# A change to a kernel

A Trainium2 kernel in raw Bass. Each change is traced through the code before it is run; then its result is given, and at the end why.

## The inputs

The reference program's inputs, by name, type and shape:

~~~text
r_dense_x: float32 [2048, 128]
ids: int32 [2048, 26]
tbl_0: float32 [1250, 128]
tbl_1: float32 [125000, 128]
tbl_2: float32 [1000, 128]
tbl_3: float32 [1000, 128]
tbl_4: float32 [12500, 128]
tbl_5: float32 [1250, 128]
tbl_6: float32 [12500, 128]
tbl_7: float32 [12500, 128]
tbl_8: float32 [1250, 128]
tbl_9: float32 [1250, 128]
tbl_10: float32 [12500, 128]
tbl_11: float32 [12500, 128]
tbl_12: float32 [1250, 128]
tbl_13: float32 [12500, 128]
tbl_14: float32 [1000, 128]
tbl_15: float32 [1000, 128]
tbl_16: float32 [12500, 128]
tbl_17: float32 [1000, 128]
tbl_18: float32 [12500, 128]
tbl_19: float32 [1250, 128]
tbl_20: float32 [1250, 128]
tbl_21: float32 [1250, 128]
tbl_22: float32 [1000, 128]
tbl_23: float32 [1000, 128]
tbl_24: float32 [1250, 128]
tbl_25: float32 [1000, 128]
W_top1: float32 [479, 512]
b_top1: float32 [512]
W_top2: float32 [512, 256]
b_top2: float32 [256]
W_top3: float32 [256, 1]
~~~

## The kernel

This version passes the check below.

~~~python
from contextlib import ExitStack
import numpy as np
import concourse.bass as bass
from concourse import mybir
F32 = mybir.dt.float32
F32R = mybir.dt.float32r
I32 = mybir.dt.int32
ALU = mybir.AluOpType
ACT = mybir.ActivationFunctionType
P = 128
D = 128
TABLES = 26
F = TABLES + 1
HID1, HID2 = 512, 256
HALF = 2 * P
TILES, HALVES = 16, 8
VROWS, SPRAYED = 125, 112
CHUNKS = [8] * 8
KEPT = len(CHUNKS)
CHUNK_AT = [sum(CHUNKS[:n]) for n in range(KEPT + 1)]
UNIT = 2
UNITS = CHUNK_AT[KEPT] // UNIT
HOTS = 10
IDS = 3
PAIRS = (KEPT + 1) // 2
PAIR = [range(2 * p, min(2 * p + 2, KEPT)) for p in range(PAIRS)]
WHOLE_FIRST = 4
SPLIT_AT = {n: i for i, n in enumerate([*range(WHOLE_FIRST, KEPT), *range(WHOLE_FIRST)])}
SIZES = sorted(set(CHUNKS))
ROW_NO_AT = {n: sum(SIZES[:i]) for i, n in enumerate(SIZES)}
GATHERED = TABLES - KEPT
GROUPS = [range(f, min(f + 4, GATHERED)) for f in range(0, GATHERED, 4)]
TURNS = len(GROUPS)
ROWS = GATHERED + 12
FEATS = 2
FOUR = 4 * F
BATCH = 8
BATCHES = 4
GROUPED = P // 4
FROM_ROW = (0, 0, 0, 64)
PLACE = (0, 1, 2, 0)
PLACES = 3
WIDTH = 3
RECTS = [(3, 5), (6, 8), (9, 11), (12, 14), (15, 18), (18, 20), (21, 24), (24, 26), (1, 2)]
RECT_AT = [sum(x[1] for x in RECTS[:n]) for n in range(len(RECTS))]
ZP_CHUNKS = 4
PACK = 16 * 4 * len(RECTS)
PACKS = [(i, j) for i in range(len(RECTS)) for j in range(4)]
LAST_BY_SP, LAST_BY_ACT, LAST_BY_POOL = PACKS[:17], PACKS[17:30], PACKS[30:]
OUTS = 7
def feat_turns():
    order = [("ids", 0, n) for n in range(PAIRS)]
    for n in range(PAIRS):
        order += [("pair", 0, n), ("tile", 0, n)]
    order += [("tile", 0, PAIRS), ("ids", 1, 0), ("ids", 1, 1)]
    for t in range(1, TILES):
        h = t // 2
        if t % 2 == 0:
            order += [("tile", t, 0), ("pair", h, 2), ("tile", t, 1), ("ids", h + 1, 0), ("ids", h + 1, 1),
                      ("pair", h, 3), ("tile", t, 2), ("tile", t, 3), ("tile", t, 4)]
        elif h + 1 < HALVES:
            order += [("tile", t, 0), ("tile", t, 1), ("ids", h + 1, 2), ("pair", h + 1, 0), ("tile", t, 2),
                      ("ids", h + 1, 3), ("pair", h + 1, 1), ("tile", t, 3), ("tile", t, 4)]
        else:
            order += [("tile", t, n) for n in range(TURNS)]
    return {x: n for n, x in enumerate(x for x in order if x[0] == "tile" or x[1] < HALVES)}
FEAT_AT = feat_turns()
def units_before(h, n):
    return UNITS * h + CHUNK_AT[n] // UNIT
def row_at(t, f):
    return (GATHERED * t + f) % ROWS
def turns_before(t, f):
    x = GATHERED * t + f - ROWS
    return 0 if x < 0 else TURNS * (x // GATHERED) + x % GATHERED // 4 + 1
def bass_dlrm_tower(nc, dense_t, ids_gathered, ids_kept, gathered, kept, w1, b1, w2, b2, w3, out):
    with ExitStack() as ctx:
        def sb(name, shape, dt=F32):
            return ctx.enter_context(nc.sbuf_tensor(name, shape, dt))
        def lo(name, shape):
            at = (nc.sbuf_base + 31) // 32 * 32
            part = ctx.enter_context(nc.sbuf_tensor(name, shape, F32R, align_bytes=32))
            return part, nc.alloc_sbuf_tensor_at(f"{name}_before", shape, F32, offset=at)
        def pb(name, shape):
            return ctx.enter_context(nc.psum_tensor(name, shape, F32))
        def sem(name):
            return ctx.enter_context(nc.semaphore(name))
        ident, ident_r = sb("ident", [P, P]), sb("ident_r", [P, PAIRS], F32R)
        row_int, row_no = sb("row_int", [P, sum(SIZES)], I32), sb("row_no", [P, sum(SIZES)])
        table_hi = sb("table_hi", [VROWS, CHUNK_AT[KEPT], D], F32R)
        table_lo, table = lo("table_lo", [VROWS, CHUNK_AT[KEPT], D])
        ids_now = sb("ids_now", [P, TILES, GATHERED], I32)
        rows = sb("rows", [P, ROWS, D])
        at = (nc.sbuf_base + 31) // 32 * 32
        ids_few_no = ctx.enter_context(nc.sbuf_tensor("ids_few_no", [P, 2, HALF], F32R, align_bytes=32))
        ids_few = nc.alloc_sbuf_tensor_at("ids_few", [PAIRS, 2, HALF], I32, offset=at)
        ids_all = sb("ids_all", [P, IDS, 2, HALF])
        hot = sb("hot", [P, HOTS, UNIT, HALF], F32R)
        dense = sb("dense", [P, HALF])
        feat = [sb(f"feat{i}", [P, P * F]) for i in range(FEATS)]
        stage = sb("stage", [P, KEPT, P])
        z = sb("z", [P, 2 * PLACES, TABLES, GROUPED])
        zp_hi = sb("zp_hi", [P, 8, ZP_CHUNKS, GROUPED], F32R)
        zp_lo, zp = zip(*[lo(f"zp_lo{i}", [P, 8, ZP_CHUNKS, GROUPED]) for i in range(2)])
        w1_hi = sb("w1_hi", [P, ZP_CHUNKS, HID1], F32R)
        w1_lo, w1_sb = lo("w1_lo", [P, ZP_CHUNKS, HID1])
        w2_hi = sb("w2_hi", [P, HID1 // P, HID2], F32R)
        w2_lo, w2_sb = lo("w2_lo", [P, HID1 // P, HID2])
        w3_sb = sb("w3_sb", [P, HID2 // P])
        b1_sb = sb("b1_sb", [P, HID1 // P])
        b2_sb = sb("b2_sb", [P, HID2 // P])
        hid1_hi = sb("hid1_hi", [P, HID1 // P, HALF], F32R)
        hid1_lo, hid1 = lo("hid1_lo", [P, HID1 // P, HALF])
        hid2 = sb("hid2", [P, HID2 // P, HALF])
        y = hid2[0:1, 0, :]
        ps_feat = [pb(f"ps_feat{i}", [P, 512]) for i in range(2)]
        ps_gram = [pb(f"ps_gram{i}", [P, BATCH, P]) for i in range(2)]
        ps_mlp = [pb(f"ps_mlp{i}", [P, 512]) for i in range(2)]
        constants_set = sem("constants_set")
        ident_ready = sem("ident_ready")
        row_no_ready = sem("row_no_ready")
        weights_landed = sem("weights_landed")
        biases_landed = sem("biases_landed")
        weights_hi, weights_split = sem("weights_hi"), sem("weights_split")
        table_landed = [sem(f"table_landed{n}") for n in range(KEPT)]
        hi_ready, lo_ready = sem("hi_ready"), sem("lo_ready")
        ids_landed = sem("ids_landed")
        rows_landed = [[sem(f"rows_landed{i}_{n}") for n in range(TURNS)] for i in range(2)]
        ids_few_landed, ids_few_ready = sem("ids_few_landed"), sem("ids_few_ready")
        ids_spread = sem("ids_spread")
        dense_landed, dense_put = sem("dense_landed"), sem("dense_put")
        hot_built, hot_free = sem("hot_built"), sem("hot_free")
        turned, emptied = sem("turned"), sem("emptied")
        unstaged = sem("unstaged")
        gram_done = sem("gram_done")
        z_by_act, z_by_dve = sem("z_by_act"), sem("z_by_dve")
        packed = [sem(f"packed{i}") for i in range(2)]
        packed_by_pool = sem("packed_by_pool")
        packed_dense = [sem(f"packed_dense{i}") for i in range(2)]
        zp_hi_ready, zp_lo_ready = sem("zp_hi_ready"), sem("zp_lo_ready")
        hid1_hi_ready, hid1_lo_ready = sem("hid1_hi_ready"), sem("hid1_lo_ready")
        mlp_done, mlp_copied = sem("mlp_done"), sem("mlp_copied")
        y_written = sem("y_written")
        last_gram = ps_gram[0][:].rearrange("p (i a) b -> p i (a b)", i=2)
        block = ctx.enter_context(nc.Block())
        def mlp_bank(at):
            n = at - OUTS * (HALVES - 1)
            return ps_feat[n] if n in (0, 1) else last_gram[:, n - 2, :] if n in (2, 3) else ps_mlp[at % 2]
        def feature(t, first, stop):
            return feat[t % FEATS][:].rearrange("d (c j f) -> d f j c", j=4, f=F)[:, first:stop, :, :]
        def by_group(x):
            return x.rearrange("d f (j c) -> d f j c", j=4)
        def load_table(eng, n):
            x = kept[n].rearrange("(p c) d -> p (c d)", c=CHUNKS[n])
            for rows_of in (slice(0, SPRAYED), slice(SPRAYED, VROWS)):
                eng.dma_start(table[rows_of, CHUNK_AT[n]:CHUNK_AT[n + 1], :].rearrange("p c d -> p (c d)"),
                              x[rows_of, :]).then_inc(table_landed[n], 16)
        def pack_rects(eng, t, rects, done=None):
            h = t // 2
            eng.wait_ge(z_by_dve, BATCHES // 2 * (t + 1) + (t == TILES - 1))
            eng.wait_ge(z_by_act, BATCHES // 2 * (t + 1))
            for i, j in rects:
                (g, height), at = RECTS[i], RECT_AT[i]
                eng.dma_start(zp[h % 2][at:at + height, 4 * (t % 2) + j, 0:WIDTH, :],
                              z[F * j:F * j + height, PLACES * (t % 2) + PLACE[j], g - 1:g - 1 + WIDTH, :]
                              ).then_inc(done or packed[t % 2], 16)
        @block.sync
        def _(sp):
            def load_ids(h):
                if h > 0:
                    sp.wait_ge(ids_spread, PAIRS * h)
                else:
                    sp.wait_ge(constants_set, 2)
                sp.dma_start(ids_few[:], ids_kept[:, h * HALF:(h + 1) * HALF].rearrange("(p k) s -> p k s", k=2)
                             ).then_inc(ids_few_landed, 16)
            def load_dense(h):
                if h > 0:
                    sp.wait_ge(dense_put, 2 * h)
                sp.dma_start(dense[:], dense_t[:, h * HALF:(h + 1) * HALF]).then_inc(dense_landed, 16)
            def pack(t):
                h = t // 2
                if t % 2 == 0:
                    if h >= 2:
                        sp.wait_ge(mlp_done, OUTS * (h - 2) + HID1 // P)
                    sp.dma_start(zp[h % 2][:, :, ZP_CHUNKS - 1, :], dense_t[:, h * HALF:(h + 1) * HALF].rearrange(
                        "d (j c) -> d j c", c=GROUPED)).then_inc(packed_dense[h % 2], 16)
                pack_rects(sp, t, PACKS if t < TILES - 1 else LAST_BY_SP)
            load_ids(0)
            for n in range(KEPT):
                load_table(sp, n)
            load_dense(0)
            load_ids(1)
            sp.dma_start(w1_sb[:], w1).then_inc(weights_landed, 16)
            sp.dma_start(w2_sb[:], w2.rearrange("(k p) m -> p k m", p=P)).then_inc(weights_landed, 16)
            sp.dma_start(w3_sb[:], w3).then_inc(biases_landed, 16)
            sp.dma_start(b1_sb[:], b1).then_inc(biases_landed, 16)
            sp.dma_start(b2_sb[:], b2).then_inc(biases_landed, 16)
            load_dense(1)
            for t in range(2, TILES + 2):
                h = t // 2
                more = h + 1 < HALVES
                if t % 2 == 0 and more:
                    load_ids(h + 1)
                pack(t - 2)
                if t % 2 == 1 and more:
                    load_dense(h + 1)
        @block.gpsimd
        def _(pool):
            for n in SIZES:
                nc.gpsimd.iota(row_int[:, ROW_NO_AT[n]:ROW_NO_AT[n] + n], [[1, n]], base=0, channel_multiplier=n
                               ).then_inc(row_no_ready, 1)
            pool.wait_ge(constants_set, 1)
            nc.gpsimd.affine_select(out=ident[:], in_=ident[:], compare_op=ALU.not_equal, fill=1.0, base=0,
                                    pattern=[[-1, P]], channel_multiplier=1).then_inc(ident_ready, 1)
            pool.wait_ge(ids_landed, 16)
            for t in range(TILES):
                for n, group in enumerate(GROUPS):
                    if turns_before(t, group.stop - 1) > 0:
                        pool.wait_ge(turned, turns_before(t, group.stop - 1))
                    for f in group:
                        nc.gpsimd.indirect_dma_start(
                            rows[:, row_at(t, f), :], None, gathered[f],
                            bass.IndirectOffsetOnAxis(ap=ids_now[:, t, f:f + 1], axis=0),
                        ).then_inc(rows_landed[t % 2][n], 16)
            pack_rects(pool, TILES - 1, LAST_BY_POOL, packed_by_pool)
        @block.tensor
        def _(pe):
            def bank_free(at):
                if at >= 2:
                    pe.wait_ge(emptied, at - 1)
            def turn(t, n):
                at = FEAT_AT["tile", t, n]
                pe.wait_ge(rows_landed[t % 2][n], 16 * len(GROUPS[n]) * (t // 2 + 1))
                bank_free(at)
                for k, f in enumerate(GROUPS[n]):
                    mm = nc.tensor.transpose(ps_feat[at % 2][:, k * P:(k + 1) * P], rows[:, row_at(t, f), :], ident[:])
                mm.then_inc(turned, 1)
            def spread_ids(h, p):
                if h >= HALVES:
                    return
                at = FEAT_AT["ids", h, p]
                if p == 0:
                    pe.wait_ge(ids_few_ready, h + 1)
                bank_free(at)
                nc.tensor.matmul(ps_feat[at % 2][:], ident_r[:, p:p + 1].broadcast_to([P, P]),
                                 ids_few_no[:].rearrange("p k s -> p (k s)"), start=True, stop=True).then_inc(ids_spread, 1)
            def look_up(h, p):
                if h >= HALVES:
                    return
                at = FEAT_AT["pair", h, p]
                bank_free(at)
                for k, n in enumerate(PAIR[p]):
                    result = ps_feat[at % 2][:, k * HALF:(k + 1) * HALF]
                    whole = h == 0 and n < WHOLE_FIRST
                    if whole:
                        pe.wait_ge(table_landed[n], 16 * 2)
                    elif h <= 1:
                        pe.wait_ge(lo_ready, SPLIT_AT[n] + 1)
                    for i in range(CHUNKS[n] // UNIT):
                        u = units_before(h, n) + i
                        pe.wait_ge(hot_built, u + 1)
                        for c in range(UNIT):
                            ch = UNIT * i + c
                            first, last = ch == 0, ch == CHUNKS[n] - 1
                            columns = hot[0:VROWS, u % HOTS, c, :]
                            if whole:
                                mm = nc.tensor.matmul(result, table[:, CHUNK_AT[n] + ch, :], columns.bitcast(F32),
                                                      start=first, stop=last)
                            else:
                                nc.tensor.matmul(result, table_hi[:, CHUNK_AT[n] + ch, :], columns,
                                                 start=first, stop=False)
                                mm = nc.tensor.matmul(result, table_lo[:, CHUNK_AT[n] + ch, :], columns,
                                                      start=False, stop=last)
                        mm.then_inc(hot_free, 1)
            def products(t, b):
                x = feat[t % FEATS]
                if b == 0:
                    pe.wait_ge(emptied, max(FEAT_AT["tile", t, TURNS - 1], FEAT_AT["pair", t // 2, PAIRS - 1]) + 1)
                    pe.wait_ge(dense_put, t + 1)
                    if t % 2 == 1:
                        pe.wait_ge(unstaged, t // 2 + 1)
                at = BATCHES * t + b
                if at >= 2:
                    pe.wait_ge([z_by_dve, z_by_act][at % 2], at // 2)
                for c in range(BATCH):
                    four = x[:, FOUR * (BATCH * b + c):FOUR * (BATCH * b + c + 1)]
                    mm = nc.tensor.matmul(ps_gram[at % 2][0:FOUR, c, 0:FOUR], four, four, start=True, stop=True)
                mm.then_inc(gram_done, 1)
            def chunk(x, c):
                return x[:, :, c, :] if len(x.shape) == 4 else x[:, c, :]
            def split_matmuls(at, w_hi, w_lo, x_hi, x_lo, n):
                if at >= 2:
                    pe.wait_ge(mlp_copied, at - 1)
                for c in range(ZP_CHUNKS):
                    for k, (w, x) in enumerate([(w_hi, x_hi), (w_hi, x_lo), (w_lo, x_hi)]):
                        mm = nc.tensor.matmul(ps_mlp[at % 2][:, 0:HALF], w[:, c, n * P:(n + 1) * P], chunk(x, c),
                                              start=(c == 0 and k == 0), stop=(c == ZP_CHUNKS - 1 and k == 2))
                mm.then_inc(mlp_done, 1)
            def three(at, w_hi, w_lo, x_hi, x_lo, n, c, first, last):
                for k, (w, x) in enumerate([(w_hi, x_hi), (w_hi, x_lo), (w_lo, x_hi)]):
                    mm = nc.tensor.matmul(mlp_bank(at)[:, 0:HALF], w[:, c, n * P:(n + 1) * P], chunk(x, c),
                                          start=(first and k == 0), stop=(last and k == 2))
                return mm
            def last_layer1_dense():
                h = HALVES - 1
                pe.wait_ge(zp_lo_ready, h + 1)
                pe.wait_ge(emptied, len(FEAT_AT))
                for n in range(HID1 // P):
                    if n == 2:
                        pe.wait_ge(z_by_dve, BATCHES // 2 * TILES)
                    three(OUTS * h + n, w1_hi, w1_lo, zp_hi, zp_lo[h % 2], n, ZP_CHUNKS - 1, True, False)
            def last_layer1():
                h = HALVES - 1
                pe.wait_ge(zp_lo_ready, h + 3)
                for n in range(HID1 // P):
                    for c in range(ZP_CHUNKS - 1):
                        mm = three(OUTS * h + n, w1_hi, w1_lo, zp_hi, zp_lo[h % 2], n, c, False, c == ZP_CHUNKS - 2)
                    mm.then_inc(mlp_done, 1)
            def last_layer2():
                h = HALVES - 1
                at = OUTS * h + HID1 // P
                for c in range(HID1 // P):
                    pe.wait_ge(hid1_lo_ready, HID1 // P * h + c + 1)
                    if c == 0:
                        pe.wait_ge(mlp_copied, OUTS * h)
                    for n in range(HID2 // P):
                        mm = three(at + n, w2_hi, w2_lo, hid1_hi, hid1_lo, n, c, c == 0, c == HID1 // P - 1)
                        if c == HID1 // P - 1:
                            mm.then_inc(mlp_done, 1)
            def layer1(h, n):
                if h < 0:
                    return
                if n == 0:
                    pe.wait_ge(zp_lo_ready, h + 1)
                    if h == 0:
                        pe.wait_ge(weights_split, 2)
                split_matmuls(OUTS * h + n, w1_hi, w1_lo, zp_hi, zp_lo[h % 2], n)
            def layer2(h, n):
                if h < 0:
                    return
                if n == 0:
                    pe.wait_ge(hid1_lo_ready, HID1 // P * (h + 1))
                split_matmuls(OUTS * h + HID1 // P + n, w2_hi, w2_lo, hid1_hi, hid1_lo, n)
            def layer3(h):
                if h < 0:
                    return
                if h == 0:
                    pe.wait_ge(biases_landed, 16 * 3)
                at = OUTS * h + OUTS - 1
                pe.wait_ge(mlp_copied, at)
                for c in range(HID2 // P):
                    mm = nc.tensor.matmul(mlp_bank(at)[0:1, 0:HALF], w3_sb[:, c:c + 1], hid2[:, c, :],
                                          start=(c == 0), stop=(c == HID2 // P - 1))
                mm.then_inc(mlp_done, 1)
            def even(t):
                h = t // 2
                products(t - 1, 0)
                turn(t, 0)
                products(t - 1, 1)
                look_up(h, 2)
                turn(t, 1)
                products(t - 1, 2)
                spread_ids(h + 1, 0)
                products(t - 1, 3)
                spread_ids(h + 1, 1)
                look_up(h, 3)
                turn(t, 2)
                layer2(h - 3, 0)
                turn(t, 3)
                turn(t, 4)
                layer2(h - 3, 1)
            def odd(t):
                h = t // 2
                products(t - 1, 0)
                turn(t, 0)
                products(t - 1, 1)
                layer3(h - 3)
                turn(t, 1)
                products(t - 1, 2)
                spread_ids(h + 1, 2)
                products(t - 1, 3)
                look_up(h + 1, 0)
                turn(t, 2)
                layer1(h - 2, 0)
                spread_ids(h + 1, 3)
                layer1(h - 2, 1)
                look_up(h + 1, 1)
                turn(t, 3)
                layer1(h - 2, 2)
                turn(t, 4)
                layer1(h - 2, 3)
            def last_odd(t):
                h = t // 2
                products(t - 1, 0)
                turn(t, 0)
                products(t - 1, 1)
                layer3(h - 3)
                turn(t, 1)
                layer1(h - 2, 0)
                products(t - 1, 2)
                layer1(h - 2, 1)
                layer1(h - 2, 2)
                turn(t, 2)
                layer1(h - 2, 3)
                products(t - 1, 3)
                layer2(h - 2, 0)
                layer2(h - 2, 1)
                turn(t, 3)
                layer3(h - 2)
                layer1(h - 1, 0)
                layer1(h - 1, 1)
                turn(t, 4)
                layer1(h - 1, 2)
            pe.wait_ge(ident_ready, 2)
            for p in range(PAIRS):
                spread_ids(0, p)
            for n in range(PAIRS):
                look_up(0, n)
                turn(0, n)
            turn(0, PAIRS)
            spread_ids(1, 0)
            spread_ids(1, 1)
            odd(1)
            for t in range(2, TILES - 2, 2):
                even(t)
                odd(t + 1)
            even(TILES - 2)
            last_odd(TILES - 1)
            for b in range(BATCHES):
                products(TILES - 1, b)
            h = HALVES - 2
            layer1(h, 3)
            last_layer1_dense()
            layer2(h, 0)
            layer2(h, 1)
            layer3(h)
            last_layer1()
            last_layer2()
            layer3(h + 1)
        def copy_products(eng, copy, done, t, b, groups=range(BATCH)):
            at = BATCHES * t + b
            eng.wait_ge(gram_done, at + 1)
            if t >= 2 and b < 2:
                eng.wait_ge(packed[t % 2], PACK * (t // 2))
            first, stop = groups[0], groups[-1] + 1
            for j in range(4):
                rows_of = slice(FROM_ROW[j], F * (j + 1))
                op = copy(z[rows_of, PLACES * (t % 2) + PLACE[j], :, BATCH * b + first:BATCH * b + stop],
                          ps_gram[at % 2][rows_of, first:stop, F * j + 1:F * (j + 1)].rearrange("p c g -> p g c"))
            op.then_inc(done, 1)
        @block.scalar
        def _(act):
            copy = nc.scalar.copy
            def empty_turn(t, n):
                at = FEAT_AT["tile", t, n]
                act.wait_ge(turned, TURNS * t + n + 1)
                if t >= FEATS and n == 0:
                    act.wait_ge(gram_done, BATCHES * (t - FEATS + 1))
                group = GROUPS[n]
                copy(feature(t, group.start, group.stop),
                     by_group(ps_feat[at % 2][:, 0:P * len(group)].rearrange("d (f s) -> d f s", s=P))
                     ).then_inc(emptied, 1)
            def empty_pair(h, p):
                if h >= HALVES:
                    return
                at = FEAT_AT["pair", h, p]
                first, stop = PAIR[p].start, PAIR[p].stop
                act.wait_ge(hot_free, units_before(h, stop))
                found = ps_feat[at % 2][:, 0:HALF * len(PAIR[p])].rearrange("d (f s) -> d f s", s=HALF)
                if p == 0 and h >= 1:
                    act.wait_ge(gram_done, BATCHES * (2 * h - 1))
                copy(feature(2 * h, GATHERED + first, GATHERED + stop), by_group(found[:, :, 0:P]))
                if p == 0 and h >= 1:
                    act.wait_ge(unstaged, h)
                copy(stage[:, first:stop, :], found[:, :, P:HALF]).then_inc(emptied, 1)
            def number_ids(h):
                if h >= HALVES:
                    return
                act.wait_ge(ids_few_landed, 16 * (h + 1))
                copy(ids_few_no[0:PAIRS, :, :], ids_few[:]).then_inc(ids_few_ready, 1)
            def empty_ids(h, p):
                if h >= HALVES:
                    return
                at, no = FEAT_AT["ids", h, p], PAIRS * h + p
                act.wait_ge(ids_spread, no + 1)
                if no >= IDS:
                    old = no - IDS
                    act.wait_ge(hot_built, units_before(old // PAIRS, PAIR[old % PAIRS].stop))
                copy(ids_all[:, no % IDS, :, :].rearrange("p k s -> p (k s)"), ps_feat[at % 2][:]).then_inc(emptied, 1)
            def unstage(t):
                act.wait_ge(emptied, FEAT_AT["pair", t // 2, PAIRS - 1] + 1)
                if t >= FEATS:
                    act.wait_ge(gram_done, BATCHES * (t - FEATS + 1))
                copy(feature(t, GATHERED, TABLES), by_group(stage[:])).then_inc(unstaged, 1)
            def take(t, b, groups=range(BATCH)):
                copy_products(act, copy, z_by_act, t, b, groups)
            def zp_packed(t):
                by_pool = 16 * len(LAST_BY_POOL) if t == TILES - 1 else 0
                act.wait_ge(packed[t % 2], PACK * (t // 2 + 1) - by_pool)
                if by_pool > 0:
                    act.wait_ge(packed_by_pool, by_pool)
            def split_zp(h, chunks=slice(0, ZP_CHUNKS), js=slice(0, 8)):
                copy(zp_hi[:, js, chunks, :], zp[h % 2][:, js, chunks, :]).then_inc(zp_hi_ready, 1)
            def split_half(h):
                if h < 0:
                    return
                if h >= 1:
                    act.wait_ge(mlp_done, OUTS * (h - 1) + HID1 // P)
                zp_packed(2 * h)
                zp_packed(2 * h + 1)
                act.wait_ge(packed_dense[h % 2], 16 * (h // 2 + 1))
                split_zp(h)
            def result1(h, n):
                if h < 0:
                    return
                at = OUTS * h + n
                if n == 0 and h == 0:
                    act.wait_ge(biases_landed, 16 * 3)
                act.wait_ge(mlp_done, at + 1)
                nc.scalar.activation(hid1[:, n, :], mlp_bank(at)[:, 0:HALF], ACT.Relu,
                                     bias=b1_sb[:, n:n + 1]).then_inc(mlp_copied, 1)
                act.wait_ge(mlp_copied, at + 1)
                copy(hid1_hi[:, n, :], hid1[:, n, :]).then_inc(hid1_hi_ready, 1)
            def result2(h, n):
                if h < 0:
                    return
                at = OUTS * h + HID1 // P + n
                act.wait_ge(mlp_done, at + 1)
                if n == 0 and h > 0:
                    act.wait_ge(y_written, 16 * h)
                nc.scalar.activation(hid2[:, n, :], mlp_bank(at)[:, 0:HALF], ACT.Relu,
                                     bias=b2_sb[:, n:n + 1]).then_inc(mlp_copied, 1)
            def store_y(h):
                if h < 0:
                    return
                at = OUTS * h + OUTS - 1
                act.wait_ge(mlp_done, at + 1)
                copy(y, mlp_bank(at)[0:1, 0:HALF]).then_inc(mlp_copied, 1)
                act.wait_ge(mlp_copied, at + 1)
                act.dma_start(out[h * HALF:(h + 1) * HALF, :].rearrange("b o -> o b"), y).then_inc(y_written, 16)
            def even(t):
                h = t // 2
                empty_turn(t, 0)
                take(t - 1, 1)
                number_ids(h + 1)
                empty_pair(h, 2)
                empty_turn(t, 1)
                empty_ids(h + 1, 0)
                take(t - 1, 3)
                empty_ids(h + 1, 1)
                split_half(h - 2)
                empty_pair(h, 3)
                empty_turn(t, 2)
                result2(h - 3, 0)
                empty_turn(t, 3)
                empty_turn(t, 4)
                result2(h - 3, 1)
            def odd(t):
                h = t // 2
                empty_turn(t, 0)
                take(t - 1, 1)
                store_y(h - 3)
                empty_turn(t, 1)
                empty_ids(h + 1, 2)
                take(t - 1, 3)
                unstage(t)
                empty_pair(h + 1, 0)
                empty_turn(t, 2)
                result1(h - 2, 0)
                empty_ids(h + 1, 3)
                result1(h - 2, 1)
                empty_pair(h + 1, 1)
                empty_turn(t, 3)
                result1(h - 2, 2)
                empty_turn(t, 4)
                result1(h - 2, 3)
            def last_odd(t):
                h = t // 2
                empty_turn(t, 0)
                take(t - 1, 1)
                store_y(h - 3)
                empty_turn(t, 1)
                unstage(t)
                result1(h - 2, 0)
                result1(h - 2, 1)
                result1(h - 2, 2)
                empty_turn(t, 2)
                result1(h - 2, 3)
                split_half(h - 1)
                take(t - 1, 3)
                result2(h - 2, 0)
                result2(h - 2, 1)
                empty_turn(t, 3)
                store_y(h - 2)
                result1(h - 1, 0)
                result1(h - 1, 1)
                empty_turn(t, 4)
                result1(h - 1, 2)
            def split_table(n):
                act.wait_ge(table_landed[n], 16 * 2)
                chunks = slice(CHUNK_AT[n], CHUNK_AT[n + 1])
                copy(table_hi[:, chunks, :], table[:, chunks, :]).then_inc(hi_ready, 1)
            act.dma_start(ids_now[:].rearrange("p t f -> p (t f)"), ids_gathered).then_inc(ids_landed, 16)
            number_ids(0)
            for p in range(PAIRS):
                empty_ids(0, p)
            empty_pair(0, 0)
            empty_turn(0, 0)
            for n in (4, 5, 6):
                split_table(n)
            empty_pair(0, 1)
            empty_turn(0, 1)
            for n in (7, 0, 1):
                split_table(n)
            empty_pair(0, 2)
            empty_turn(0, 2)
            number_ids(1)
            for n in (2, 3):
                split_table(n)
            empty_pair(0, 3)
            empty_turn(0, 3)
            empty_turn(0, 4)
            empty_ids(1, 0)
            empty_ids(1, 1)
            odd(1)
            for t in range(2, TILES - 2, 2):
                even(t)
                if t == 2:
                    act.wait_ge(weights_landed, 16 * 2)
                    copy(w1_hi[:], w1_sb[:]).then_inc(weights_hi, 1)
                    copy(w2_hi[:], w2_sb[:]).then_inc(weights_hi, 1)
                odd(t + 1)
            even(TILES - 2)
            last_odd(TILES - 1)
            h = HALVES - 2
            take(TILES - 1, 1)
            take(TILES - 1, 3, range(BATCH // 2))
            act.wait_ge(packed_dense[(h + 1) % 2], 16 * ((h + 1) // 2 + 1))
            act.wait_ge(mlp_done, OUTS * h + HID1 // P)
            split_zp(h + 1, slice(ZP_CHUNKS - 1, ZP_CHUNKS))
            result1(h, 3)
            pack_rects(act, TILES - 1, LAST_BY_ACT)
            result2(h, 0)
            zp_packed(TILES - 2)
            split_zp(h + 1, slice(0, ZP_CHUNKS - 1), slice(0, 4))
            result2(h, 1)
            zp_packed(TILES - 1)
            split_zp(h + 1, slice(0, ZP_CHUNKS - 1), slice(4, 8))
            store_y(h)
            for n in range(HID1 // P):
                result1(h + 1, n)
            result2(h + 1, 0)
            result2(h + 1, 1)
            store_y(h + 1)
            act.wait_ge(y_written, 16 * HALVES)
        @block.vector
        def _(dve):
            copy = nc.vector.tensor_copy
            def rest(lo, x, hi):
                return nc.vector.tensor_tensor(lo, x, hi.bitcast(F32), ALU.subtract)
            def build(h, p):
                if h >= HALVES:
                    return
                dve.wait_ge(emptied, FEAT_AT["ids", h, p] + 1)
                ids = ids_all[:, (PAIRS * h + p) % IDS, :, :]
                for k, n in enumerate(PAIR[p]):
                    no = ROW_NO_AT[CHUNKS[n]]
                    for i in range(CHUNKS[n] // UNIT):
                        u = units_before(h, n) + i
                        if u >= HOTS:
                            dve.wait_ge(hot_free, u - HOTS + 1)
                        for c in range(UNIT):
                            op = nc.vector.tensor_scalar(hot[0:VROWS, u % HOTS, c, :], ids[0:VROWS, k, :],
                                                         row_no[0:VROWS, no + UNIT * i + c:no + UNIT * i + c + 1], None,
                                                         ALU.is_equal)
                        op.then_inc(hot_built, 1)
            def put_dense(t):
                dve.wait_ge(dense_landed, 16 * (t // 2 + 1))
                if t >= FEATS:
                    dve.wait_ge(gram_done, BATCHES * (t - FEATS + 1))
                copy(feature(t, TABLES, F)[:, 0, :, :],
                     dense[:, P * (t % 2):P * (t % 2 + 1)].rearrange("d (j c) -> d j c", j=4)).then_inc(dense_put, 1)
            def take(t, b, groups=range(BATCH)):
                copy_products(dve, copy, z_by_dve, t, b, groups)
            def rest_zp(h, part=0, chunks=slice(0, ZP_CHUNKS), js=slice(0, 8)):
                if h < 0:
                    return
                dve.wait_ge(zp_hi_ready, h + part + 1)
                rest(zp_lo[h % 2][:, js, chunks, :], zp[h % 2][:, js, chunks, :], zp_hi[:, js, chunks, :]
                     ).then_inc(zp_lo_ready, 1)
            def rest_hid1(h, n):
                if h < 0:
                    return
                dve.wait_ge(hid1_hi_ready, HID1 // P * h + n + 1)
                rest(hid1_lo[:, n, :], hid1[:, n, :], hid1_hi[:, n, :]).then_inc(hid1_lo_ready, 1)
            def even(t):
                h = t // 2
                take(t - 1, 0)
                rest_hid1(h - 3, 3)
                build(h, 3)
                take(t - 1, 2)
                put_dense(t)
                build(h + 1, 0)
                rest_zp(h - 2)
            def odd(t):
                h = t // 2
                take(t - 1, 0)
                take(t - 1, 2)
                put_dense(t)
                build(h + 1, 1)
                rest_hid1(h - 2, 0)
                rest_hid1(h - 2, 1)
                build(h + 1, 2)
                rest_hid1(h - 2, 2)
            def last_odd(t):
                h = t // 2
                take(t - 1, 0)
                put_dense(t)
                rest_hid1(h - 2, 0)
                take(t - 1, 2)
                for n in range(1, HID1 // P):
                    rest_hid1(h - 2, n)
                rest_zp(h - 1)
                for n in range(3):
                    rest_hid1(h - 1, n)
            def split_table(n):
                dve.wait_ge(hi_ready, SPLIT_AT[n] + 1)
                if n < WHOLE_FIRST:
                    dve.wait_ge(hot_free, units_before(0, n + 1))
                chunks = slice(CHUNK_AT[n], CHUNK_AT[n + 1])
                rest(table_lo[:, chunks, :], table[:, chunks, :], table_hi[:, chunks, :]).then_inc(lo_ready, 1)
            nc.vector.memset(ident[:], 0.0).then_inc(constants_set, 1)
            nc.vector.memset(ids_few_no[:].bitcast(F32), 0.0).then_inc(constants_set, 1)
            dve.wait_ge(row_no_ready, len(SIZES))
            copy(row_no[:], row_int[:]).then_inc(row_no_ready, 1)
            dve.wait_ge(ident_ready, 1)
            copy(ident_r[:], ident[:, 0:PAIRS]).then_inc(ident_ready, 1)
            dve.wait_ge(row_no_ready, len(SIZES) + 1)
            build(0, 0)
            build(0, 1)
            build(0, 2)
            for n in range(WHOLE_FIRST, KEPT):
                split_table(n)
            put_dense(0)
            build(0, 3)
            split_table(0)
            split_table(1)
            take(0, 0)
            split_table(2)
            build(1, 0)
            split_table(3)
            take(0, 2)
            put_dense(1)
            build(1, 1)
            build(1, 2)
            for t in range(2, TILES - 2, 2):
                even(t)
                if t == 2:
                    dve.wait_ge(weights_hi, 2)
                    rest(w1_lo[:], w1_sb[:], w1_hi[:]).then_inc(weights_split, 1)
                    rest(w2_lo[:], w2_sb[:], w2_hi[:]).then_inc(weights_split, 1)
                odd(t + 1)
            even(TILES - 2)
            last_odd(TILES - 1)
            h = HALVES - 2
            take(TILES - 1, 0)
            take(TILES - 1, 2)
            take(TILES - 1, 3, range(BATCH // 2, BATCH))
            rest_zp(h + 1, 0, slice(ZP_CHUNKS - 1, ZP_CHUNKS))
            rest_hid1(h, 3)
            rest_zp(h + 1, 1, slice(0, ZP_CHUNKS - 1), slice(0, 4))
            rest_zp(h + 1, 2, slice(0, ZP_CHUNKS - 1), slice(4, 8))
            for n in range(HID1 // P):
                rest_hid1(h + 1, n)
def lay_out_w1(w1, order):
    w = np.zeros((P, ZP_CHUNKS, w1.shape[1]), w1.dtype)
    i, j = np.triu_indices(F, k=1)
    row = np.full((F, F), -1)
    row[i, j] = row[j, i] = np.arange(len(i))
    done = set()
    for (first, height), at in zip(RECTS, RECT_AT):
        for c in range(WIDTH):
            g = first + c
            if g in done:
                continue
            done.add(g)
            n = min(g, height)
            w[at:at + n, c] = w1[row[order[:n], order[g]]]
    w[:, ZP_CHUNKS - 1] = w1[len(i):]
    return w
def kernel(**inputs):
    import concourse.bacc as bacc
    from concourse.bass_utils import run_bass_kernel_spmd
    x = {k: np.asarray(v) for k, v in inputs.items()}
    tables = [x[f"tbl_{f}"] for f in range(TABLES)]
    kept = sorted(range(TABLES), key=lambda f: len(tables[f]))[:KEPT]
    gathered = [f for f in range(TABLES) if f not in kept]
    order = np.array(gathered + kept + [TABLES])
    arrays = {"in_dense_t": np.ascontiguousarray(x["r_dense_x"].T)}
    arrays["in_ids_gathered"] = np.ascontiguousarray(
        x["ids"][:, gathered].reshape(TILES, P, GATHERED).transpose(1, 0, 2).reshape(P, TILES * GATHERED))
    arrays["in_ids_kept"] = np.ascontiguousarray(x["ids"][:, kept].T)
    for f in range(TABLES):
        arrays[f"in_tbl_{f}"] = tables[f]
    arrays["in_w1"] = lay_out_w1(x["W_top1"], order)
    arrays["in_b1"] = np.ascontiguousarray(x["b_top1"].reshape(-1, P).T)
    arrays["in_w2"] = x["W_top2"]
    arrays["in_b2"] = np.ascontiguousarray(x["b_top2"].reshape(-1, P).T)
    arrays["in_w3"] = np.ascontiguousarray(x["W_top3"].reshape(-1, P).T)
    nc = bacc.Bacc("TRN2", target_bir_lowering=False, num_devices=1)
    aps = {k: nc.dram_tensor(k, a.shape, mybir.dt.from_np(a.dtype), kind="ExternalInput").ap()
           for k, a in arrays.items()}
    out = nc.dram_tensor("out_y", (x["ids"].shape[0], 1), F32, kind="ExternalOutput").ap()
    bass_dlrm_tower(nc, aps["in_dense_t"], aps["in_ids_gathered"], aps["in_ids_kept"],
                    [aps[f"in_tbl_{f}"] for f in gathered], [aps[f"in_tbl_{f}"] for f in kept],
                    aps["in_w1"], aps["in_b1"], aps["in_w2"], aps["in_b2"], aps["in_w3"], out)
    r = run_bass_kernel_spmd(nc, [arrays], core_ids=[0])
    return r.results[0]["out_y"]
~~~

## The check

Each version is built for the chip and then run in the instruction-level simulator with its race detector on. The run must end, and the outputs must be finite and agree with the reference within bounds. A version can fail by a data race, a semaphore race, a deadlock, NaN or inf, wrong values, a read of memory that it has not written, or a refusal by the build. The simulator fills memory that was never written with NaN and refuses most reads of bytes that still belong to an earlier tile.

## Change 1, to the kernel above

~~~diff
--- before.py
+++ after.py
@@ -15,13 +15,13 @@
 HALF = 2 * P
 TILES, HALVES = 16, 8
 VROWS, SPRAYED = 125, 112
-CHUNKS = [8] * 8
+CHUNKS = [8] * 8 + [10]
 KEPT = len(CHUNKS)
 CHUNK_AT = [sum(CHUNKS[:n]) for n in range(KEPT + 1)]
 UNIT = 2
 UNITS = CHUNK_AT[KEPT] // UNIT
-HOTS = 10
-IDS = 3
+HOTS = 8
+IDS = 2
 PAIRS = (KEPT + 1) // 2
 PAIR = [range(2 * p, min(2 * p + 2, KEPT)) for p in range(PAIRS)]
 WHOLE_FIRST = 4
@@ -31,7 +31,7 @@
 GATHERED = TABLES - KEPT
 GROUPS = [range(f, min(f + 4, GATHERED)) for f in range(0, GATHERED, 4)]
 TURNS = len(GROUPS)
-ROWS = GATHERED + 12
+ROWS = GATHERED + 6
 FEATS = 2
 FOUR = 4 * F
 BATCH = 8
@@ -49,18 +49,19 @@
 LAST_BY_SP, LAST_BY_ACT, LAST_BY_POOL = PACKS[:17], PACKS[17:30], PACKS[30:]
 OUTS = 7
 def feat_turns():
-    order = [("ids", 0, n) for n in range(PAIRS)]
+    order = [("ids", 0, 0), ("ids", 0, 1)]
     for n in range(PAIRS):
         order += [("pair", 0, n), ("tile", 0, n)]
-    order += [("tile", 0, PAIRS), ("ids", 1, 0), ("ids", 1, 1)]
+        order += [("ids", 0, n + 2)] if n + 2 < PAIRS else [("ids", 1, 0)] if n + 2 == PAIRS else []
+    order += [("ids", 1, 1), ("ids", 1, 2)]
     for t in range(1, TILES):
         h = t // 2
         if t % 2 == 0:
-            order += [("tile", t, 0), ("pair", h, 2), ("tile", t, 1), ("ids", h + 1, 0), ("ids", h + 1, 1),
-                      ("pair", h, 3), ("tile", t, 2), ("tile", t, 3), ("tile", t, 4)]
+            order += [("tile", t, 0), ("pair", h, 2), ("tile", t, 1), ("ids", h + 1, 0), ("pair", h, 3),
+                      ("ids", h + 1, 1), ("tile", t, 2), ("pair", h, 4), ("tile", t, 3), ("ids", h + 1, 2), ("tile", t, 4)]
         elif h + 1 < HALVES:
-            order += [("tile", t, 0), ("tile", t, 1), ("ids", h + 1, 2), ("pair", h + 1, 0), ("tile", t, 2),
-                      ("ids", h + 1, 3), ("pair", h + 1, 1), ("tile", t, 3), ("tile", t, 4)]
+            order += [("tile", t, 0), ("tile", t, 1), ("pair", h + 1, 0), ("ids", h + 1, 3), ("tile", t, 2),
+                      ("pair", h + 1, 1), ("tile", t, 3), ("ids", h + 1, 4), ("tile", t, 4)]
         else:
             order += [("tile", t, n) for n in range(TURNS)]
     return {x: n for n, x in enumerate(x for x in order if x[0] == "tile" or x[1] < HALVES)}
@@ -170,8 +171,10 @@
                     sp.wait_ge(ids_spread, PAIRS * h)
                 else:
                     sp.wait_ge(constants_set, 2)
-                sp.dma_start(ids_few[:], ids_kept[:, h * HALF:(h + 1) * HALF].rearrange("(p k) s -> p k s", k=2)
+                at = slice(h * HALF, (h + 1) * HALF)
+                sp.dma_start(ids_few[0:PAIRS - 1, :, :], ids_kept[0:KEPT - 1, at].rearrange("(p k) s -> p k s", k=2)
                              ).then_inc(ids_few_landed, 16)
+                sp.dma_start(ids_few[PAIRS - 1:PAIRS, 0, :], ids_kept[KEPT - 1:KEPT, at]).then_inc(ids_few_landed, 16)
             def load_dense(h):
                 if h > 0:
                     sp.wait_ge(dense_put, 2 * h)
@@ -188,12 +191,12 @@
             for n in range(KEPT):
                 load_table(sp, n)
             load_dense(0)
-            load_ids(1)
             sp.dma_start(w1_sb[:], w1).then_inc(weights_landed, 16)
             sp.dma_start(w2_sb[:], w2.rearrange("(k p) m -> p k m", p=P)).then_inc(weights_landed, 16)
             sp.dma_start(w3_sb[:], w3).then_inc(biases_landed, 16)
             sp.dma_start(b1_sb[:], b1).then_inc(biases_landed, 16)
             sp.dma_start(b2_sb[:], b2).then_inc(biases_landed, 16)
+            load_ids(1)
             load_dense(1)
             for t in range(2, TILES + 2):
                 h = t // 2
@@ -241,8 +244,10 @@
                 if p == 0:
                     pe.wait_ge(ids_few_ready, h + 1)
                 bank_free(at)
-                nc.tensor.matmul(ps_feat[at % 2][:], ident_r[:, p:p + 1].broadcast_to([P, P]),
-                                 ids_few_no[:].rearrange("p k s -> p (k s)"), start=True, stop=True).then_inc(ids_spread, 1)
+                n = len(PAIR[p])
+                nc.tensor.matmul(ps_feat[at % 2][:, 0:HALF * n], ident_r[:, p:p + 1].broadcast_to([P, P]),
+                                 ids_few_no[:, 0:n, :].rearrange("p k s -> p (k s)"), start=True, stop=True
+                                 ).then_inc(ids_spread, 1)
             def look_up(h, p):
                 if h >= HALVES:
                     return
@@ -360,12 +365,14 @@
                 turn(t, 1)
                 products(t - 1, 2)
                 spread_ids(h + 1, 0)
+                look_up(h, 3)
+                spread_ids(h + 1, 1)
+                layer2(h - 3, 0)
+                turn(t, 2)
+                look_up(h, 4)
+                turn(t, 3)
                 products(t - 1, 3)
-                spread_ids(h + 1, 1)
-                look_up(h, 3)
-                turn(t, 2)
-                layer2(h - 3, 0)
-                turn(t, 3)
+                spread_ids(h + 1, 2)
                 turn(t, 4)
                 layer2(h - 3, 1)
             def odd(t):
@@ -376,16 +383,16 @@
                 layer3(h - 3)
                 turn(t, 1)
                 products(t - 1, 2)
-                spread_ids(h + 1, 2)
+                look_up(h + 1, 0)
                 products(t - 1, 3)
-                look_up(h + 1, 0)
+                spread_ids(h + 1, 3)
+                layer1(h - 2, 0)
                 turn(t, 2)
-                layer1(h - 2, 0)
-                spread_ids(h + 1, 3)
                 layer1(h - 2, 1)
                 look_up(h + 1, 1)
                 turn(t, 3)
                 layer1(h - 2, 2)
+                spread_ids(h + 1, 4)
                 turn(t, 4)
                 layer1(h - 2, 3)
             def last_odd(t):
@@ -411,14 +418,17 @@
                 turn(t, 4)
                 layer1(h - 1, 2)
             pe.wait_ge(ident_ready, 2)
-            for p in range(PAIRS):
-                spread_ids(0, p)
+            spread_ids(0, 0)
+            spread_ids(0, 1)
             for n in range(PAIRS):
                 look_up(0, n)
                 turn(0, n)
-            turn(0, PAIRS)
-            spread_ids(1, 0)
+                if n + 2 < PAIRS:
+                    spread_ids(0, n + 2)
+                elif n + 2 == PAIRS:
+                    spread_ids(1, 0)
             spread_ids(1, 1)
+            spread_ids(1, 2)
             odd(1)
             for t in range(2, TILES - 2, 2):
                 even(t)
@@ -475,7 +485,7 @@
             def number_ids(h):
                 if h >= HALVES:
                     return
-                act.wait_ge(ids_few_landed, 16 * (h + 1))
+                act.wait_ge(ids_few_landed, 16 * 2 * (h + 1))
                 copy(ids_few_no[0:PAIRS, :, :], ids_few[:]).then_inc(ids_few_ready, 1)
             def empty_ids(h, p):
                 if h >= HALVES:
@@ -485,7 +495,9 @@
                 if no >= IDS:
                     old = no - IDS
                     act.wait_ge(hot_built, units_before(old // PAIRS, PAIR[old % PAIRS].stop))
-                copy(ids_all[:, no % IDS, :, :].rearrange("p k s -> p (k s)"), ps_feat[at % 2][:]).then_inc(emptied, 1)
+                n = len(PAIR[p])
+                copy(ids_all[:, no % IDS, 0:n, :].rearrange("p k s -> p (k s)"), ps_feat[at % 2][:, 0:HALF * n]
+                     ).then_inc(emptied, 1)
             def unstage(t):
                 act.wait_ge(emptied, FEAT_AT["pair", t // 2, PAIRS - 1] + 1)
                 if t >= FEATS:
@@ -545,13 +557,15 @@
                 empty_pair(h, 2)
                 empty_turn(t, 1)
                 empty_ids(h + 1, 0)
+                empty_pair(h, 3)
+                empty_ids(h + 1, 1)
+                result2(h - 3, 0)
+                empty_turn(t, 2)
+                split_half(h - 2)
+                empty_pair(h, 4)
+                empty_turn(t, 3)
                 take(t - 1, 3)
-                empty_ids(h + 1, 1)
-                split_half(h - 2)
-                empty_pair(h, 3)
-                empty_turn(t, 2)
-                result2(h - 3, 0)
-                empty_turn(t, 3)
+                empty_ids(h + 1, 2)
                 empty_turn(t, 4)
                 result2(h - 3, 1)
             def odd(t):
@@ -560,17 +574,17 @@
                 take(t - 1, 1)
                 store_y(h - 3)
                 empty_turn(t, 1)
-                empty_ids(h + 1, 2)
-                take(t - 1, 3)
                 unstage(t)
                 empty_pair(h + 1, 0)
+                take(t - 1, 3)
+                empty_ids(h + 1, 3)
+                result1(h - 2, 0)
                 empty_turn(t, 2)
-                result1(h - 2, 0)
-                empty_ids(h + 1, 3)
                 result1(h - 2, 1)
                 empty_pair(h + 1, 1)
                 empty_turn(t, 3)
                 result1(h - 2, 2)
+                empty_ids(h + 1, 4)
                 empty_turn(t, 4)
                 result1(h - 2, 3)
             def last_odd(t):
@@ -601,26 +615,33 @@
                 copy(table_hi[:, chunks, :], table[:, chunks, :]).then_inc(hi_ready, 1)
             act.dma_start(ids_now[:].rearrange("p t f -> p (t f)"), ids_gathered).then_inc(ids_landed, 16)
             number_ids(0)
-            for p in range(PAIRS):
-                empty_ids(0, p)
+            empty_ids(0, 0)
+            empty_ids(0, 1)
             empty_pair(0, 0)
             empty_turn(0, 0)
+            empty_ids(0, 2)
             for n in (4, 5, 6):
                 split_table(n)
             empty_pair(0, 1)
             empty_turn(0, 1)
-            for n in (7, 0, 1):
-                split_table(n)
+            empty_ids(0, 3)
+            split_table(7)
+            split_table(8)
             empty_pair(0, 2)
             empty_turn(0, 2)
+            empty_ids(0, 4)
             number_ids(1)
-            for n in (2, 3):
-                split_table(n)
+            split_table(0)
+            split_table(1)
             empty_pair(0, 3)
             empty_turn(0, 3)
+            empty_ids(1, 0)
+            empty_pair(0, 4)
             empty_turn(0, 4)
-            empty_ids(1, 0)
             empty_ids(1, 1)
+            split_table(2)
+            split_table(3)
+            empty_ids(1, 2)
             odd(1)
             for t in range(2, TILES - 2, 2):
                 even(t)
@@ -698,6 +719,7 @@
                 rest_hid1(h - 3, 3)
                 build(h, 3)
                 take(t - 1, 2)
+                build(h, 4)
                 put_dense(t)
                 build(h + 1, 0)
                 rest_zp(h - 2)
@@ -737,16 +759,20 @@
             dve.wait_ge(row_no_ready, len(SIZES) + 1)
             build(0, 0)
             build(0, 1)
+            split_table(4)
+            split_table(5)
             build(0, 2)
-            for n in range(WHOLE_FIRST, KEPT):
-                split_table(n)
+            split_table(6)
+            split_table(7)
+            build(0, 3)
+            split_table(8)
             put_dense(0)
-            build(0, 3)
+            build(0, 4)
             split_table(0)
             split_table(1)
+            build(1, 0)
             take(0, 0)
             split_table(2)
-            build(1, 0)
             split_table(3)
             take(0, 2)
             put_dense(1)
~~~

### Trace

**Step 1. The diff, hunk by hunk.**
- Constants: CHUNKS gains a 10, so KEPT 9, UNITS 37, PAIRS 5 and PAIR[4]=[8]. SIZES [8,10], GATHERED 17, TURNS 5. HOTS 8, IDS 2, ROWS 23.
- `feat_turns`: new order for the two ps_feat banks.
- `load_ids`: two DMAs into ids_few per half. load_ids(1) moves behind the weight loads.
- `spread_ids`/`empty_ids`: a pair of one table uses 256 columns.
- PE and ACT `even`, `odd` and start-up, and DVE start-up, reordered for pair 4 and ids 4.
- `number_ids`: waits 32 per half.
- DVE: build(h,4) added, table splits interleaved with builds.

**Step 2. Space.** Bytes per partition, rounded to 32: ident 512, ident_r 32, row_int and row_no 192, table_hi and table_lo 74·512·2=75776, ids_now 1088, rows 11776, ids_few_no 2048, ids_all 4096, hot 16384, dense 1024, feat 27648, stage 4608, z 19968, zp 12288, w1 16384, w2 8192, w3/b1/b2 96, hid1 8192, hid2 2048. The sum is 212352. The Trainium skill's SBUF page gives about 208 KiB usable, 212992 bytes. 640 bytes remain for whatever the builder reserves, against 1728 before. It fits, tightly. PSUM is unchanged at 2+4+2 banks.

**Step 3. Is ids_few[4,1,:] ever unwritten?** The DMAs fill [0:4,:,:] and [4,0,:], while `copy(ids_few_no[0:PAIRS, :, :], ids_few[:])` reads all of it. ids_few aliases ids_few_no, which DVE memsets to 0.0, and load_ids(0) waits `constants_set, 2`. So those bytes hold integer 0 and convert to 0.0 in place. In half 1 they are read again as 0. The chain ids_few_ready, ids_spread, SP, landed, ACT orders that read. Not NaN.

**Step 4. ids_few_landed.** Each half adds 32 and the wait is 32(h+1). load_ids(h) waits ids_spread 5h. Spreads of half h-1 follow ids_few_ready h, hence full arrival of its loads. No mixing of increments. The DMA shapes are [4,2,256] and [1,256] on both sides.

**Step 5. Row numbers.** iota writes columns 0:8 and 8:18; DVE waits 2 and then 3. The largest index read is 8+2·4+1=17. For table 8, p·10+c reaches 1249, matching 125 rows of 10. The length of kept[8] is 1250: eight tables have 1000 rows, and the next shortest is `tbl_0`. Integers to 1249 need 11 significant bits; the hi/lo scheme implies at least that, though the Trainium skill gives no width.

**Step 6. rows ring.** Gather g=17t+f reuses the slot of g-23. For t=1, group 1, last g=24, x=1, wait turned 1. For t=2, group 0, last g=37, x=14, wait 4. The row freed is 20 or more behind the group's first, so there is no self-wait. rows_landed for t and t+2 is 34 rows apart, beyond the ring, so the counts cannot mix. Group 4 has one row, 16 per trip.

**Step 7. Bank order.** Start: ids00, ids01, pair0, tile0, ids02, pair1, tile1, ids03, pair2, tile2, ids04, pair3, tile3, ids10, pair4, tile4, ids11, ids12 (0..17). PE and ACT list the same. Odd: tile0, tile1, pair0, ids3, tile2, pair1, tile3, ids4, tile4. Even: tile0, pair2, tile1, ids0, pair3, ids1, tile2, pair4, tile3, ids2, tile4. Both engines match both lists. Each PE write waits `emptied, at - 1`, so the bank's last reader is done.

**Step 8. Does start-up deadlock?**
- build(0,1) needs hot_free 1..8 from look_up(0,0), whose whole tables need only landing.
- empty_ids(0,2) needs hot_built 8.
- ACT splits 4,5,6; DVE splits 4,5, then build(0,2) needs emptied 5 and hot_free 16 from look_up(0,1).
- look_up(0,2) needs lo_ready 2: done.
- build(0,3) needs hot_free 24 and ids03. Split 8 has SPLIT_AT 4, so hi_ready 5, given before empty_pair(0,2).
- build(0,4), units 32..36, needs hot_free 29 from look_up(0,3), with lo_ready 4 already reached.
- number_ids(1) needs load_ids(1), hence ids_spread 5, issued before look_up(0,3).
- look_up(0,4) needs lo_ready 5.
- empty_ids(1,2), old=(1,0), needs hot_built 45. build(1,0) needs hot_free 37 and precedes take(0,0). Had take come first it would have met gram_done 1 behind spread_ids(1,2), whose bank needs only emptied 16; either closes.

Split order 4,5,6,7,8,0,1,2,3 agrees with SPLIT_AT on both engines, and splits 0..3 on DVE still wait for the whole-table lookups.

**Step 9. odd(1).** ACT empty_pair(1,0) waits gram_done 4 before take(0,3). PE does look_up(1,0), then products(0,3), which needs z_by_act 1 from take(0,1), already issued. empty_ids(1,3) needs hot_built 53: build(1,1) needs hot_free 45 from look_up(1,0). empty_ids(1,4) needs 61: build(1,2) needs hot_free 53, from look_up(1,1), whose bank needs ids13 emptied. No cycle.

**Step 10. even(2) and a middle trip.** build(1,3) needs hot_free 61 from look_up(1,2). empty_ids(2,0), old=(1,3), needs hot_built 69. build(1,4) needs hot_free 66 from look_up(1,3), behind ids20. empty_ids(2,1) needs 74. build(2,0) needs hot_free 74 from look_up(1,4), whose bank needs ids21 emptied, which needs build(1,4). empty_ids(2,2) needs hot_built 82. products(1,3) now follows turn(2,3), and ACT take(1,3) sits after empty_turn(2,3) likewise.

At h=3, result2(0,0) precedes empty_turn(6,2), as PE layer2(0,0) precedes turn(6,2), with hid1_lo_ready 4 from rest_hid1(0,3) early in DVE even. split_half(1) needs pack(3), SP iteration 5, whose waits belong to earlier tiles. In odd, layer1(h-2,0) precedes turn(t,2) and ACT result1 does too; build(h+1,2) waits behind rests 0 and 1, whose results precede empty_ids(h+1,4) on ACT.

**Step 11. Overwrites.** feat[0] is written by empty_pair(h+1,0) only after gram_done 4(2h+1), the whole of tile 2h. stage is overwritten after unstaged. hot slots wait u-7. ids_all slots wait the last build of no-2; for pair 4 only k=0 is written and only k=0 is read.

**Step 12. Last trips.** In even(14), half 8 ids and builds return early and `x[1] < HALVES` drops them from FEAT_AT. look_up(7,4) uses build(7,4). products(14,0) waits max of tile and pair(7,4); unstage(15) waits pair(7,4). The tail still waits len(FEAT_AT).

**Step 13. Weighing.** No cycle, unordered access or unwritten read was found. The riskiest new access is number_ids reading ids_few[4,1,:], closed by the aliased memset and `sp.wait_ge(constants_set, 2)`. The residual risk is the 640 spare bytes. The forecast is a pass.

Verdict before the run: it passes the check (chance of passing: 87 in 100).

### Result

The version read memory that it had not written, or went out of bounds.

~~~text
RuntimeError: Attempt to read data for sbuf tensor ids_few_50 (id: 16) accessed memory that's potentially conflicting with
  - ids_few_no (line 95, 
~~~

## Trying a fix

The message refuses a read through `ids_few` of bytes still recorded as `ids_few_no`'s; line 95 belongs to `ids_few_no`, likely its allocation, and the text is cut after it. With PAIRS 5, `load_ids` writes `ids_few[0:4,:,:]` and `ids_few[4,0,:]`. The bytes of `[4,1,:]` keep the memset made through `ids_few_no`, yet `copy(ids_few_no[0:PAIRS, :, :], ids_few[:])` reads them as `ids_few`. The split load for an odd KEPT set this off; eight tables filled every row. Step 3 saw the overlap but took aliased zeros for enough. A repair must keep that gap out of every `ids_few` read, or have it written under `ids_few` before each. A memset through `ids_few` would serve only half 0, since the copy hands the bytes back. Two copies from partition 0, five rows of k=0 and four of k=1, serve every half.

~~~diff
--- before.py
+++ after.py
@@ -487,5 +487,6 @@
                     return
                 act.wait_ge(ids_few_landed, 16 * 2 * (h + 1))
-                copy(ids_few_no[0:PAIRS, :, :], ids_few[:]).then_inc(ids_few_ready, 1)
+                copy(ids_few_no[0:PAIRS, 0, :], ids_few[0:PAIRS, 0, :])
+                copy(ids_few_no[0:KEPT // 2, 1, :], ids_few[0:KEPT // 2, 1, :]).then_inc(ids_few_ready, 1)
             def empty_ids(h, p):
                 if h >= HALVES:
~~~

Both copies read only bytes the two DMAs wrote, in every half. `ids_few_no[4,1,:]` keeps its memset zeros for the matmuls. The count stays one per half, on the second copy; `empty_pair` already signals two ScalarE copies that way. No space is added. The risks are ownership tracked more coarsely than bytes, which would trip over the mixed partition 4, and a later fault in the reordered trips that this early stop hid. A pass is likely. Chance of passing: 85 in 100.

The patched version passed the check.

The run confirms that the read of `[4,1,:]` was what stopped the version, and that partition 4 may be shared by both names; it was not run on a chip. The patch removes the refused read, since no copy touches that row any more. It only quiets the check: by the code the row holds ordered zeros with and without it, so the results are what the zeros already gave and no fault that a chip would meet is mended. No order is added and no part of the change is given up; one ScalarE copy becomes two, with one increment.

## Why change 1 failed

The rule is the printed check's: the simulator "refuses most reads of bytes that still belong to an earlier tile". Before the change one DMA filled all of `ids_few`, so the full copy was safe. By the code a chip would not be harmed (not run): the bytes were ordered zeros, `spread_ids` takes `0:n` with n=1 for pair 4, and the other pairs weight partition 4 by zero.

The trace in hindsight. Step 3 reached the exact bytes but asked only whether they held a finite, ordered value. The check sets a second condition, on whose bytes they are. Asking who writes `[4,1,:]` under the name `ids_few` before `number_ids(0)` finds nobody: the two DMAs cover 4·2 + 1 = 9 of the 10 rows that `ids_few[:]` reads.

Its remark on half 1 has the same gap: the copy would write that row again as `ids_few_no`, and the two DMAs skip it again. Step 13 repeats the error by naming this access as the riskiest and closing it with the memset. The space sum of 212352 bytes, the slot waits and the bank order stand, and the patched version keeps them.

To carry over. When a change makes a tensor laid over another one ragged, such as an odd last pair, compare the elements last written under the name being read with the whole range that each later instruction reads under it. A memset under the other name does not count for this checker.
